# A change to a kernel

A Trainium2 kernel in Tile for eight cores. Each change is traced through the code before it is run; then its result is given, and at the end why.

## The reference

~~~python
import numpy as np
import jax
import jax.numpy as jnp
def _softmax(x, axis=-1):
    return jax.nn.softmax(x, axis=axis)
def _gelu(x):
    return jax.nn.gelu(x, approximate=True)
def _silu(x):
    return jax.nn.silu(x)
def _sigmoid(x):
    return jax.nn.sigmoid(x)
def _layernorm(x, axis=-1, eps=1e-05):
    m = jnp.mean(x, axis=axis, keepdims=True)
    v = jnp.var(x, axis=axis, keepdims=True)
    return (x - m) / jnp.sqrt(v + eps)
def _scatter_add(tgt, idx, src, axis=0):
    return tgt.at[idx].add(src)
def _segment_sum(src, seg, n):
    return jax.ops.segment_sum(src, seg, n)
kernel_name = 'mk_xattn_seq_d1_seqx_r2_543892'
def setup_float32(seed: int=0):
    np.random.seed(seed)
    _w = jnp.asarray
    def _rec_inputs():
        import jax
        import jax.numpy as jnp
        _rk = jax.random.key(0)
        x = -0.0001548 + 1 * jax.random.normal(jax.random.fold_in(_rk, 1), (2, 1024, 640), jnp.float32)
        _lenS = 1024 - jax.random.randint(jax.random.fold_in(_rk, 7), (2,), 0, max(1, 1024 // 4) + 1, jnp.int32)
        _lenS2 = 2048 - jax.random.randint(jax.random.fold_in(_rk, 8), (2,), 0, max(1, 2048 // 4) + 1, jnp.int32)
        _ctx_768P = jax.random.normal(jax.random.fold_in(_rk, 11), (2, 16, 384), jnp.float32)
        _ctx_768c = jax.random.dirichlet(jax.random.fold_in(_rk, 511), 0.3 * jnp.ones((16,), jnp.float32), (2, 2048))
        _ctx_768t = jnp.einsum('bsk,bkd->bsd', _ctx_768c, _ctx_768P)
        _ctx_768t = _ctx_768t * jax.lax.rsqrt(jnp.mean(jnp.square(_ctx_768t)) + 1e-12) * 0.953939
        ctx_768 = 0.00141353 + 0.998943 * (_ctx_768t + 0.3 * jax.random.normal(jax.random.fold_in(_rk, 611), (2, 2048, 384), jnp.float32))
        return (x, ctx_768)
    x, ctx_768 = _rec_inputs()
    def _L0_xattn_setup():
        import jax, jax.numpy as jnp
        import numpy as np
        HEADS = 8
        NUM_TOKENS = 4
        CROSS_ATTENTION_DIM = 384
        def _mha(q, k, v, heads=HEADS):
            B, Sq, H = q.shape
            Sk = k.shape[1]
            d = H // heads
            qh = q.reshape(B, Sq, heads, d).transpose(0, 2, 1, 3)
            kh = k.reshape(B, Sk, heads, d).transpose(0, 2, 1, 3)
            vh = v.reshape(B, Sk, heads, d).transpose(0, 2, 1, 3)
            scores = jnp.einsum('bhqd,bhkd->bhqk', qh, kh) * jnp.asarray(d, q.dtype) ** (-0.5)
            probs = jax.nn.softmax(scores, axis=-1)
            out = jnp.einsum('bhqk,bhkd->bhqd', probs, vh)
            return out.transpose(0, 2, 1, 3).reshape(B, Sq, H)
        key = jax.random.key(0)
        ks = jax.random.split(key, 10)
        B, S, H, CAD, T = (4, 512, 640, CROSS_ATTENTION_DIM, NUM_TOKENS)
        sc = 0.02
        return {'hidden_states': jax.random.normal(ks[0], (B, S, H), jnp.float32), 'encoder_hidden_states': jax.random.normal(ks[1], (B, 77 + T, CAD), jnp.float32), 'Wq': jax.random.normal(ks[2], (H, H), jnp.float32) * sc, 'Wk': jax.random.normal(ks[3], (CAD, H), jnp.float32) * sc, 'Wv': jax.random.normal(ks[4], (CAD, H), jnp.float32) * sc, 'Wq_ca': jax.random.normal(ks[5], (T, H), jnp.float32) * sc, 'Wk_ca': jax.random.normal(ks[6], (CAD, H), jnp.float32) * sc, 'Wv_ca': jax.random.normal(ks[7], (CAD, H), jnp.float32) * sc, 'Wout': jax.random.normal(ks[8], (H, H), jnp.float32) * sc, 'b_out': jnp.zeros((H,), jnp.float32)}
    _L0_xattn_all = _L0_xattn_setup()
    _L0_xattn_in = {k: v for k, v in _L0_xattn_all.items() if k in ('Wq', 'Wk', 'Wv', 'Wq_ca', 'Wk_ca', 'Wv_ca', 'Wout', 'b_out')}
    del _L0_xattn_all
    return {'x': x, 'ctx_768': ctx_768, 'L0_xattn_Wq': _L0_xattn_in['Wq'], 'L0_xattn_Wk': _L0_xattn_in['Wk'], 'L0_xattn_Wv': _L0_xattn_in['Wv'], 'L0_xattn_Wq_ca': _L0_xattn_in['Wq_ca'], 'L0_xattn_Wk_ca': _L0_xattn_in['Wk_ca'], 'L0_xattn_Wv_ca': _L0_xattn_in['Wv_ca'], 'L0_xattn_Wout': _L0_xattn_in['Wout'], 'L0_xattn_b_out': _L0_xattn_in['b_out']}
def reference_float32(x, ctx_768, L0_xattn_Wq, L0_xattn_Wk, L0_xattn_Wv, L0_xattn_Wq_ca, L0_xattn_Wk_ca, L0_xattn_Wv_ca, L0_xattn_Wout, L0_xattn_b_out):
    import jax
    import jax.numpy as jnp
    def _L0_xattn_ref(hidden_states, encoder_hidden_states, Wq, Wk, Wv, Wq_ca, Wk_ca, Wv_ca, Wout, b_out):
        import jax, jax.numpy as jnp
        import numpy as np
        HEADS = 8
        NUM_TOKENS = 4
        CROSS_ATTENTION_DIM = 384
        def _mha(q, k, v, heads=HEADS):
            B, Sq, H = q.shape
            Sk = k.shape[1]
            d = H // heads
            qh = q.reshape(B, Sq, heads, d).transpose(0, 2, 1, 3)
            kh = k.reshape(B, Sk, heads, d).transpose(0, 2, 1, 3)
            vh = v.reshape(B, Sk, heads, d).transpose(0, 2, 1, 3)
            scores = jnp.einsum('bhqd,bhkd->bhqk', qh, kh) * jnp.asarray(d, q.dtype) ** (-0.5)
            probs = jax.nn.softmax(scores, axis=-1)
            out = jnp.einsum('bhqk,bhkd->bhqd', probs, vh)
            return out.transpose(0, 2, 1, 3).reshape(B, Sq, H)
        residual = hidden_states
        unet_size = residual.shape[1]
        end_pos = encoder_hidden_states.shape[1] - NUM_TOKENS
        enc = encoder_hidden_states[:, :end_pos, :]
        ca = encoder_hidden_states[:, end_pos:, :]
        query = hidden_states @ Wq
        keyt = enc @ Wk
        valt = enc @ Wv
        hs = _mha(query, keyt, valt)
        ca_q1 = jnp.einsum('btc,th->bch', ca, Wq_ca)
        indices = np.linspace(0, CROSS_ATTENTION_DIM - 1, unet_size).astype(np.int64)
        ca_q1 = ca_q1[:, indices, :]
        ca_hs1 = _mha(ca_q1, residual, residual)
        ca_q2 = ca_hs1 @ Wq
        ca_k2 = ca @ Wk_ca
        ca_v2 = ca @ Wv_ca
        ca_hs2 = _mha(ca_q2, ca_k2, ca_v2)
        out = hs + ca_hs2
        out = out @ Wout + b_out
        out = out + residual
        return out
    x = _L0_xattn_ref(x, ctx_768, L0_xattn_Wq, L0_xattn_Wk, L0_xattn_Wv, L0_xattn_Wq_ca, L0_xattn_Wk_ca, L0_xattn_Wv_ca, L0_xattn_Wout, L0_xattn_b_out)
    return x
_drawn_inputs = setup_float32
def setup_float32(seed=0):
    import zlib
    import numpy as np
    out = dict(_drawn_inputs(seed))
    spreads = {'L0_xattn_b_out': (0.0, 0.1)}
    factors = {'L0_xattn_Wq': 8.0, 'L0_xattn_Wk': 8.0, 'L0_xattn_Wq_ca': 8.0, 'L0_xattn_Wk_ca': 8.0}
    for name, (base, spread) in spreads.items():
        noise = np.random.default_rng([zlib.crc32(name.encode()), seed]).standard_normal(out[name].shape)
        drawn = base * np.exp(spread * noise) if base else spread * noise
        out[name] = jnp.asarray(drawn.astype(out[name].dtype))
    for name, factor in factors.items():
        out[name] = (out[name] * factor).astype(out[name].dtype)
    return out
def setup_inputs():
    return {k: jnp.asarray(v).astype(jnp.bfloat16) for k, v in setup_float32(0).items()}
def reference(**inputs):
    out = reference_float32(**{k: v.astype(jnp.float32) for k, v in inputs.items()})
    return jax.tree.map(lambda v: v.astype(jnp.bfloat16), out)
~~~

## The kernel

This version passes the check below.

~~~python
from contextlib import ExitStack
import ml_dtypes
import numpy as np
from concourse import bass, mybir
from concourse.libnrt import (
    PhysicalAddress,
    get_dma_mask_from_physical,
    logical_to_physical_core_id,
)
BF = mybir.dt.bfloat16
F32 = mybir.dt.float32
I32 = mybir.dt.int32
AF = mybir.ActivationFunctionType
ALU = mybir.AluOpType
AX = mybir.AxisListType
POOL = mybir.EngineType.Pool
SP = mybir.EngineType.SP
SHIFT = 48.0
U = 99
NK = 2044
ISC = 80.0 ** -0.5
def input_shard_spec():
    return {
        "x": ("core_a", None, None),
        "ctx_768": ("core_a", None, None),
        "L0_xattn_Wk": (None, ("core_b", "hbm")),
        "L0_xattn_Wv": (None, ("core_b", "hbm")),
    }
def _consts():
    hd = np.arange(640)
    m = (hd[:, None] // 80 == np.arange(8)[None, :]).astype(np.float32)
    mask_hd = m.reshape(5, 128, 8).transpose(1, 0, 2).reshape(128, 40)
    p = np.arange(128)
    mask_g = ((p[:, None] % 32) // 4 == np.arange(8)[None, :]).astype(np.float32)
    rep = np.zeros((128, 128), np.float32)
    rep[:4] = p[None, :] % 4 == np.arange(4)[:, None]
    ident = np.eye(128, dtype=np.float32)
    cst = np.concatenate([ident, rep, mask_hd, mask_g], axis=1).astype(ml_dtypes.bfloat16)
    idx = np.linspace(0, 383, 1024).astype(np.int64)
    e = np.zeros((4, U, 256), np.float32)
    for j in range(4):
        for r in range(256):
            e[j, idx[256 * j + r] - 95 * j, r] = 1.0
    return cst, e.astype(ml_dtypes.bfloat16)
def _peer(arm, rank):
    chip = arm.logical - arm.logical % 8
    phys = logical_to_physical_core_id(chip + rank, arm.node_id_4)
    pa = PhysicalAddress.from_phys(phys, node_id=arm.node_id_4)
    mask = get_dma_mask_from_physical(int(arm) % 128, phys)
    return pa, mask
CH = ((0, 128), (128, 64), (192, 32), (224, 32))
OFF = (0, 0, 0, 32)
NC = len(CH)
L_MIN, L_MAX = 1e-24, 1e30
NCHK = 27
def kernel(tc, ins, outs):
    nc = tc.nc
    out = outs[0]
    x = ins["x"][0]
    ctx = ins["ctx_768"][0]
    Wq, Wk, Wv = ins["L0_xattn_Wq"], ins["L0_xattn_Wk"], ins["L0_xattn_Wv"]
    Wqca, Wkca, Wvca = ins["L0_xattn_Wq_ca"], ins["L0_xattn_Wk_ca"], ins["L0_xattn_Wv_ca"]
    Wout, bout = ins["L0_xattn_Wout"], ins["L0_xattn_b_out"]
    cst_np, e_np = _consts()
    cst_d = nc.inline_tensor(cst_np, name="cst_tab")
    e_d = nc.inline_tensor(e_np, name="e_tab")
    groups = [list(range(8))]
    ENG = {
        mybir.EngineType.PE, mybir.EngineType.Activation, mybir.EngineType.DVE,
        mybir.EngineType.SP, mybir.EngineType.Pool,
    }
    with (
        tc.tile_pool(name="w", bufs=1) as wp,
        tc.tile_pool(name="pt", bufs=4) as ptp,
        tc.tile_pool(name="tmp", bufs=2) as tp,
        tc.tile_pool(name="ps", bufs=2, space=bass.MemoryType.PSUM) as ps,
        tc.tile_pool(name="po", bufs=2, space=bass.MemoryType.PSUM) as po,
        tc.tile_pool(name="pm", bufs=2, space=bass.MemoryType.PSUM) as pm,
        tc.manual_schedule(engines=ENG),
    ):
        def w(name, shape, dt=BF):
            return wp.tile(shape, dt, name=name)
        cst = w("cst", [128, 304])
        ident = cst[:, 0:128]
        rep = cst[0:4, 128:256]
        mhd = cst[:, 256:296].rearrange("p (k h) -> p k h", h=8)
        mg = cst[:, 296:304]
        wqca = w("wqca", [4, 640])
        wql = w("wql", [128, 5, 160])
        wkv = w("wkv", [128, 3, 2, 160])
        wqf = w("wqf", [128, 5, 640])
        wkca = w("wkca", [128, 3, 640])
        wvca = w("wvca", [128, 3, 640])
        wo = w("wo", [128, 5, 640])
        xT = w("xT", [128, 5, 1024])
        cT = w("cT", [128, 3, 2048])
        xa = w("xa", [128, 8, 8, 81])
        ca4 = w("ca4", [4, U])
        esel = w("esel", [U, 256])
        KVn = w("KVn", [128, 2, 16, 2, 128])
        QT = w("QT", [128, 2, 4, 256])
        KT = w("KT", [128, 16, 2, 128])
        P1 = w("P1", [128, 8, 800 + 32])
        warm = w("warm", [128, 512])
        def stile():
            return ps.tile([128, 2, 512], F32, name="s")
        def otile():
            return po.tile([128, 512], F32, name="o")
        def mtile():
            return pm.tile([128, 512], F32, name="m")
        flip = [0]
        def stt():
            flip[0] ^= 1
            return otile() if flip[0] else mtile()
        kq = lambda t: t.rearrange("(k p) n -> p k n", p=128)
        Vt = lambda kt, h, kk: KVn[:kk, 1, kt, h, 0:81]
        nc.vector.memset(warm[:], 0.0)
        nc.vector.memset(QT[64:128].rearrange("p h d q -> p (h d q)").bitcast(F32), 0.0)
        nc.vector.memset(KT[64:128, 0:4].rearrange("p k h q -> p (k h q)").bitcast(F32), 0.0)
        jP = nc.gpsimd.partition_id() % 4
        nc.gpsimd.dma_start(out=ca4[:], in_=ctx[NK:NK + 4, bass.ds(jP * 95, U)])
        nc.gpsimd.dma_start(out=cst[:], in_=cst_d[:, :])
        nc.gpsimd.dma_start(out=wqca[:], in_=Wqca[:, :])
        jA = nc.scalar.partition_id() % 4
        nc.scalar.dma_start(out=wql[:], in_=kq(Wq[:, :])[:, :, bass.ds(jA * 160, 160)])
        for i in range(4):
            nc.sync.dma_start_transpose(out=xT[:, :, i * 256:(i + 1) * 256], in_=x[i * 256:(i + 1) * 256, :])
        def ld_ctx(eng, i):
            eng.dma_start_transpose(out=cT[:, :, i * 512:(i + 1) * 512], in_=ctx[i * 512:(i + 1) * 512, :])
        nc.scalar.dma_start(out=wkv[:, :, 0, :], in_=kq(Wk[:, :]))
        nc.scalar.dma_start(out=wkv[:, :, 1, :], in_=kq(Wv[:, :]))
        for i in range(4):
            ld_ctx(nc.sync, i)
        nc.vector.memset(KVn[:, 1, :, :, 80:81], 1.0)
        chk = w("chk", [128, NCHK], F32)
        nc.vector.memset(chk[:], 1.0)
        onef = w("onef", [128, 1], F32)
        nc.vector.memset(onef[:], 1.0)
        junk = w("junk", [128, 1120])
        nc.gpsimd.memset(KVn[:, 0, 4:16, :, 80:128], 0.0)
        nc.gpsimd.memset(P1[:, :, 792:832], 0.0)
        nc.gpsimd.memset(xa[:, :, :, 80:81], 1.0)
        outr0 = w("outr0", [128, 8, 640])
        outrb = w("outrb", [128, 8, 640])
        outr = [outr0[:], outrb[0:64], outrb[64:96], outrb[96:128]]
        v2bd = w("v2bd", [128, 8, 80])
        p2e = w("p2e", [128, 256])
        hsr = [w(f"hsr{c}", [128, 4, 160]) for c in range(NC)]
        nc.gpsimd.memset(v2bd[:].rearrange("p h d -> p (h d)").bitcast(F32), 0.0)
        nc.gpsimd.memset(p2e[:].bitcast(F32), 0.0)
        for c in range(1, NC):
            nc.gpsimd.memset(hsr[c][:].rearrange("p j n -> p (j n)").bitcast(F32), 0.0)
        hTs = [w(f"hT{c}", [128, 5, max(nr, 64)]) for c, (lo, nr) in enumerate(CH)]
        for c in (2, 3):
            nc.gpsimd.memset(hTs[c][:].rearrange("p k q -> p (k q)").bitcast(F32), 0.0)
        mw = mtile()
        for i in range(9):
            nc.tensor.matmul(mw[:], lhsT=warm[:, 0:128], rhs=warm[:], start=True, stop=True)
        def q_piece(i):
            m = stt()
            for h in range(2):
                for k in range(5):
                    nc.tensor.matmul(
                        m[:80, h * 256:h * 256 + 256], lhsT=wql[:, k, h * 80:h * 80 + 80],
                        rhs=xT[:, k, i * 256:(i + 1) * 256], start=k == 0, stop=k == 4,
                    )
            nc.vector.tensor_copy(
                out=QT[:80, :, i, :], in_=m[:80, :].rearrange("p (h q) -> p h q", h=2)
            )
        q_piece(0)
        q_piece(1)
        wbd = w("wbd", [128, 5, 8, 4])
        t0 = pm.tile([128, 5, 4], BF, name="m")
        for k in range(5):
            nc.tensor.transpose(t0[:, k, :], wqca[:, k * 128:(k + 1) * 128], ident[0:4, 0:4])
        nc.vector.tensor_tensor(
            wbd[:], t0[:].unsqueeze(2).broadcast_to([128, 5, 8, 4]),
            mhd.unsqueeze(3).broadcast_to([128, 5, 8, 4]), op=ALU.mult,
        )
        cab = w("cab", [128, 8, U])
        m = mtile()
        nc.tensor.matmul(m[:, 0:U], lhsT=rep, rhs=ca4[:], start=True, stop=True)
        nc.vector.tensor_tensor(
            cab[:], m[:, 0:U].unsqueeze(1).broadcast_to([128, 8, U]),
            mg.unsqueeze(2).broadcast_to([128, 8, U]), op=ALU.mult,
        )
        q_piece(2)
        q_piece(3)
        G = w("G", [128, 256])
        m = mtile()
        for k in range(5):
            for i in range(4):
                nc.tensor.matmul(
                    m[32 * i:32 * i + 32, 0:256], lhsT=wbd[:, k, :, :].rearrange("p h t -> p (h t)"),
                    rhs=xT[:, k, i * 256:(i + 1) * 256], start=k == 0, stop=k == 4,
                    tile_position=(0, 32 * i),
                )
        nc.vector.tensor_copy(out=G[:], in_=m[:, 0:256])
        def b_scores(sub, n, g):
            st = stile()
            for i in (2 * g, 2 * g + 1):
                nc.tensor.matmul(
                    st[:, i % 2, 0:4 * U], lhsT=G[32 * i:32 * i + 32, sub * 128:sub * 128 + 128],
                    rhs=cab[32 * i:32 * i + 32, 4 * n:4 * n + 4, :].rearrange("p h u -> p (h u)"),
                    start=True, stop=True, tile_position=(32 * i, 0),
                )
            nc.scalar.activation(
                out=P1[:, 4 * g:4 * g + 4, :].rearrange("p (i s) f -> p i s f", s=2)[
                    :, :, sub, 4 * n * U:4 * n * U + 4 * U],
                in_=st[:, :, 0:4 * U], func=AF.Exp, scale=ISC,
            )
        def k_direct(h):
            m = stt()
            for k in range(3):
                nc.tensor.matmul(
                    m[:80, :], lhsT=wkv[:, k, 0, h * 80:h * 80 + 80], rhs=cT[:, k, 0:512],
                    start=k == 0, stop=k == 2,
                )
            nc.vector.tensor_copy(out=KT[:80, 0:4, h, :], in_=m[:80, :].rearrange("p (k q) -> p k q", k=4))
        def v_pair(kt):
            m = stt()
            for i in range(2):
                for k in range(3):
                    nc.tensor.matmul(
                        m[:, i * 160:i * 160 + 160], lhsT=cT[:, k, (kt + i) * 128:(kt + i + 1) * 128],
                        rhs=wkv[:, k, 1, :], start=k == 0, stop=k == 2,
                    )
            nc.vector.tensor_copy(
                out=KVn[:, 1, kt:kt + 2, :, 0:80], in_=m[:, 0:320].rearrange("p (k h d) -> p k h d", k=2, h=2)
            )
        def kv_tile(kt):
            m = stt() if kt < 8 else mtile()
            for k in range(3):
                nc.tensor.matmul(
                    m[:, 0:320], lhsT=cT[:, k, kt * 128:(kt + 1) * 128],
                    rhs=wkv[:, k, :, :].rearrange("p a n -> p (a n)"), start=k == 0, stop=k == 2,
                )
            nc.vector.tensor_copy(
                out=KVn[:, :, kt, :, 0:80], in_=m[:, 0:320].rearrange("p (a h d) -> p a h d", a=2, h=2)
            )
        def kt_tr(n):
            nc.sync.dma_start_transpose(
                out=KT[:, 4 * n:4 * n + 4, :, :].rearrange("p k h q -> p (k h) q"),
                in_=KVn[:, 0, 4 * n:4 * n + 4, :, :].rearrange("p k h d -> p (k h d)"),
            )
        k_direct(0)
        b_scores(0, 0, 0)
        b_scores(0, 0, 1)
        k_direct(1)
        b_scores(0, 1, 0)
        v_pair(0)
        b_scores(0, 1, 1)
        v_pair(2)
        b_scores(1, 0, 0)
        kv_tile(4)
        b_scores(1, 0, 1)
        kv_tile(5)
        b_scores(1, 1, 0)
        kv_tile(6)
        b_scores(1, 1, 1)
        kv_tile(7)
        kt_tr(1)
        car = w("car", [128, 3, 8, 4])
        nc.gpsimd.tensor_copy(out=car[:], in_=cT[:, :, NK:NK + 4].unsqueeze(2).broadcast_to([128, 3, 8, 4]))
        hsf = w("hsf", [128, 8, 1280])
        outf = w("outf", [128, 8, 1280])
        xn = hsf[:, 0:4, :].rearrange("p k n -> p (k n)").rearrange("p (k n) -> p k n", n=640)
        for g in range(2):
            nc.gpsimd.dma_start(
                out=xn[:, 4 * g:4 * g + 4, :],
                in_=x[g * 512:(g + 1) * 512, :].rearrange("(k p) n -> p k n", p=128),
            )
        for g in range(8):
            nc.gpsimd.tensor_copy(out=xa[:, g, :, 0:80], in_=xn[:, g, :].rearrange("p (h d) -> p h d", d=80))
        nc.gpsimd.dma_start(out=esel[:], in_=e_d[bass.ds(jP, 1), :, :].rearrange("a u r -> (a u) r"))
        xb0 = w("xb0", [128, 640], F32)
        xb1 = w("xb1", [128, 2, 320], F32)
        xo0 = w("xo0", [128, 640])
        xo1 = w("xo1", [128, 2, 320])
        br0 = w("br0", [128, 640])
        br1 = w("br1", [128, 320])
        brow = bout[:].rearrange("(o n) -> o n", o=1)
        nc.gpsimd.dma_start(out=xo0[:], in_=x[bass.ds(jP * 256, 128), :])
        nc.gpsimd.dma_start(out=br0[:], in_=brow.broadcast_to([128, 640]))
        for n in range(2):
            nc.gpsimd.dma_start(
                out=xo1[64 * n:64 * n + 64, :, :],
                in_=x[bass.ds(jP * 256 + 128, 128), n * 320:n * 320 + 320].rearrange("(c p) n -> p c n", p=64),
            )
            nc.gpsimd.dma_start(
                out=br1[64 * n:64 * n + 64, :], in_=brow[:, n * 320:n * 320 + 320].broadcast_to([64, 320])
            )
        nc.gpsimd.tensor_tensor(xb0[:], xo0[:], br0[:], op=ALU.add)
        nc.gpsimd.tensor_tensor(xb1[:], xo1[:], br1[:].unsqueeze(1).broadcast_to([128, 2, 320]), op=ALU.add)
        c1 = w("c1", [128, 8, 80])
        r1 = chk[:, 16:24].unsqueeze(2)
        c1T = w("c1T", [128, 5, U])
        mx = w("mx", [U, 8, 1], F32)
        d2 = w("d2", [U, 8, 4], F32)
        sm = w("sm", [U, 8, 1], F32)
        p2 = w("p2", [U, 8, 4])
        q2T = w("q2T", [128, 5, U])
        k2bd = w("k2bd", [128, 5, 8, 4])
        fill = []
        def finite(src, rows, col):
            nc.vector.tensor_scalar(
                out=junk[:rows, 0:src.free_size()], in0=src, scalar1=0.0, scalar2=1.0, op0=ALU.mult, op1=ALU.add,
                accum_out=chk[:rows, col:col + 1],
            )
        def b_av(n):
            o = mtile()
            o4 = o[:, 0:324].rearrange("p (h d) -> p h d", d=81)
            for h in range(4):
                def one(h=h):
                    for kt in range(8):
                        hh = 4 * n + h
                        nc.tensor.matmul(
                            o4[:, h, :], lhsT=P1[:, kt, hh * U:hh * U + 128], rhs=xa[:, kt, hh, :],
                            start=kt == 0, stop=kt == 7,
                        )
                yield one
            def ev():
                nc.vector.reciprocal(r1[:U, 4 * n:4 * n + 4, :], o4[:U, :, 80:81])
                nc.vector.tensor_tensor(
                    c1[:U, 4 * n:4 * n + 4, :], o4[:U, :, 0:80],
                    r1[:U, 4 * n:4 * n + 4, :].broadcast_to([U, 4, 80]), op=ALU.mult,
                )
            ev()
        def b_late():
            yield from b_av(0)
            yield from b_av(1)
            def k2():
                o = mtile()
                o5 = o[:, 0:20].rearrange("p (m u) -> p m u", u=4)
                for m in range(5):
                    for k in range(3):
                        nc.tensor.matmul(
                            o5[:, m, :], lhsT=wkca[:, k, m * 128:(m + 1) * 128], rhs=cT[:, k, NK:NK + 4],
                            start=k == 0, stop=k == 2,
                        )
                nc.vector.tensor_tensor(
                    k2bd[:], o5.unsqueeze(2).broadcast_to([128, 5, 8, 4]),
                    mhd.unsqueeze(3).broadcast_to([128, 5, 8, 4]), op=ALU.mult,
                )
            yield k2
            def v2(n):
                o = mtile()
                for k in range(3):
                    nc.tensor.matmul(
                        o[:32, 0:320], lhsT=car[:, k, :, :].rearrange("p h t -> p (h t)"),
                        rhs=wvca[:, k, n * 320:(n + 1) * 320], start=k == 0, stop=k == 2,
                    )
                nc.vector.tensor_tensor(
                    v2bd[:32, 4 * n:4 * n + 4, :], o[:32, 0:320].rearrange("p (h d) -> p h d", d=80),
                    mg[:32, 4 * n:4 * n + 4].unsqueeze(2).broadcast_to([32, 4, 80]), op=ALU.mult,
                )
            yield lambda: v2(0)
            yield lambda: v2(1)
            def tr():
                c1f = c1[:U].rearrange("p h d -> p (h d)")
                finite(c1f, U, 24)
                t1 = pm.tile([128, 5, 100], BF, name="m")
                for k in range(5):
                    nc.tensor.transpose(t1[:, k, 0:U], c1f[:, k * 128:(k + 1) * 128], ident[:U, :U])
                nc.vector.tensor_copy(out=c1T[:], in_=t1[:, :, 0:U])
            yield tr
            o = mtile()
            o5 = o[:, 0:5 * U].rearrange("p (m u) -> p m u", u=U)
            for m in range(5):
                def q2(m=m):
                    for k in range(5):
                        nc.tensor.matmul(
                            o5[:, m, :], lhsT=wqf[:, k, m * 128:(m + 1) * 128], rhs=c1T[:, k, :],
                            start=k == 0, stop=k == 4,
                        )
                yield q2
            nc.vector.tensor_copy(out=q2T[:], in_=o5)
            def sc2():
                o = mtile()
                for m in range(5):
                    nc.tensor.matmul(
                        o[:U, 0:32], lhsT=q2T[:, m, :], rhs=k2bd[:, m, :, :].rearrange("p h t -> p (h t)"),
                        start=m == 0, stop=m == 4,
                    )
                sc = o[:U, 0:32].rearrange("p (h t) -> p h t", t=4)
                nc.vector.reduce_max(mx[:], sc, axis=AX.X)
                nc.vector.tensor_tensor(d2[:], sc, mx[:].broadcast_to([U, 8, 4]), op=ALU.subtract)
                nc.scalar.activation(out=d2[:], in_=d2[:], func=AF.Exp, scale=ISC)
                nc.vector.reduce_sum(sm[:], d2[:], axis=AX.X)
                nc.vector.reciprocal(sm[:], sm[:])
                nc.vector.tensor_tensor(p2[:], d2[:], sm[:].broadcast_to([U, 8, 4]), op=ALU.mult)
                return p2
            box = []
            yield lambda: box.append(sc2())
            def ex():
                o = mtile()
                nc.tensor.matmul(
                    o[:32, 0:256], lhsT=box[0][:].rearrange("p h t -> p (h t)"), rhs=esel[:], start=True, stop=True
                )
                nc.vector.tensor_copy(out=p2e[:32], in_=o[:32, 0:256])
            yield ex
        ngrp = [nr * 4 // 128 for lo, nr in CH]
        g0 = [sum(ngrp[:c]) for c in range(NC)]
        HS = w("HS", [128, 8, 160])
        hsn = [HS[:, g0[c]:g0[c] + ngrp[c], :] for c in range(NC)]
        def send_hs(cc, c):
            nr = CH[c][1]
            g = 128 // nr
            for arm in tc.SwitchCoreId([POOL], n=256):
                r = arm.logical % 8
                b0, jj = r - r % 4, r % 4
                for d in range(4):
                    pa, mask = _peer(arm, b0 + d)
                    cc.remote_dma(
                        hsr[c][:nr, jj, :], hsn[c][nr * (d % g):nr * (d % g) + nr, d // g, :], remote_sem=cc.sems[c],
                        pid=pa.pnc, routing_id=pa.rid, dma_engine_mask=mask,
                    )
        def wait_hs(cc, c):
            for arm in tc.SwitchCoreId([POOL], n=256):
                r = arm.logical % 8
                tot = sum(bin(_peer(arm, r - r % 4 + q)[1]).count("1") for q in range(4))
                cc.wait_inc(cc.sems[c], tot, acquire=[hsr[c][:CH[c][1]]])
        def send_res(cc, c, res):
            nr = CH[c][1]
            for arm in tc.SwitchCoreId([POOL], n=256):
                r = arm.logical % 8
                pa, mask = _peer(arm, 0)
                if c == 0:
                    parts = [(outr[c][:, r, :], res[:])]
                else:
                    parts = [
                        (outr[c][:, r, n * 320:n * 320 + 320], res[64 * n + OFF[c]:64 * n + OFF[c] + nr, :])
                        for n in range(2)
                    ]
                for dst, src in parts:
                    cc.remote_dma(
                        dst, src, remote_sem=cc.sems[NC + c],
                        pid=pa.pnc, routing_id=pa.rid, dma_engine_mask=mask,
                    )
        def store(cc, c):
            lo, nr = CH[c]
            ov = out[:, :, :].rearrange("b (d q) n -> q (b d) n", d=4)[lo:lo + nr]
            k = (2, 2, 4, 8)[c]
            for arm in tc.SwitchCoreId([POOL, SP], n=256):
                if arm.logical % 8 == 0:
                    tot = sum(bin(_peer(arm, q)[1]).count("1") for q in range(8)) * (1 if c == 0 else 2)
                    cc.wait_inc(cc.sems[NC + c], tot, acquire=[outr[c]])
                    for q in range(0, 8, k):
                        nc.sync.dma_start(out=ov[:, q:q + k, :], in_=outr[c][:, q:q + k, :])
        def out_proj(cc, c):
            lo, nr = CH[c]
            hr = hsr[c][:].rearrange("p j n -> p (j n)")
            v2f = v2bd[:].rearrange("p h d -> p (h d)")
            hT = hTs[c]
            of = OFF[c]
            res = w(f"res{c}", [128, 640 if c == 0 else 320])
            def trs(a, b):
                mt = mtile()
                for m in range(a, b):
                    oo = mt[:, (m - a) * nr:(m - a) * nr + nr]
                    nc.tensor.matmul(oo, lhsT=hr[:, m * 128:(m + 1) * 128], rhs=ident[:, :nr], start=True, stop=False)
                    nc.tensor.matmul(
                        oo, lhsT=v2f[:, m * 128:(m + 1) * 128], rhs=p2e[:, lo:lo + nr], start=False, stop=True,
                    )
                nc.vector.tensor_copy(
                    out=hT[:, a:b, of:of + nr], in_=mt[:, 0:(b - a) * nr].rearrange("p (m q) -> p m q", q=nr)
                )
            if c == 0:
                yield lambda: trs(0, 4)
                yield lambda: trs(4, 5)
                for n in range(2):
                    def mm(n=n):
                        mt = mtile()
                        for k in range(5):
                            nc.tensor.matmul(
                                mt[:, 0:320], lhsT=hT[:, k, :], rhs=wo[:, k, n * 320:(n + 1) * 320],
                                start=k == 0, stop=k == 4,
                            )
                        nc.vector.tensor_tensor(
                            res[:, n * 320:(n + 1) * 320], mt[:, 0:320], xb0[:, n * 320:(n + 1) * 320], op=ALU.add
                        )
                    yield mm
            else:
                yield lambda: trs(0, 5)
                def mm():
                    mt = mtile()
                    for k in range(5):
                        for n in range(2):
                            nc.tensor.matmul(
                                mt[64 * n:64 * n + 64, 0:320], lhsT=hT[:, k, :],
                                rhs=wo[:, k, n * 320:(n + 1) * 320], start=k == 0, stop=k == 4,
                                tile_position=(0, 64 * n),
                            )
                    nc.vector.tensor_tensor(res[:], mt[:, 0:320], xb1[:, min(c - 1, 1), :], op=ALU.add)
                yield mm
            yield lambda: send_res(cc, c, res)
        steps = [(c, i) for c, (lo, nr) in enumerate(CH) for i in range(16 * nr // 128)]
        NS = len(steps)
        acc = {}
        def scores(i):
            c, t = steps[i]
            lo, nr = CH[c]
            kp = 128 // nr
            s = stile()
            sf = s[:].rearrange("p a n -> p (a n)")
            for a in range(kp):
                for h in range(2):
                    o0 = (a * 2 + h) * 4 * nr
                    nc.tensor.matmul(
                        sf[:, o0:o0 + 4 * nr], lhsT=KT[:, kp * t + a, h, :], rhs=QT[:, h, :, lo:lo + nr],
                        start=True, stop=True,
                    )
            P = ptp.tile([128, 1024], BF, name="P")
            nc.scalar.activation(out=P[:], in_=sf, func=AF.Exp, scale=ISC, bias=-SHIFT)
            return P
        def av(i, P):
            c, t = steps[i]
            nr = CH[c][1]
            kp = 128 // nr
            ng = ngrp[c]
            if t == 0:
                if c == 0:
                    acc[c] = [otile()[:, 0:324].rearrange("p (g e) -> p g e", e=81) for h in range(2)]
                else:
                    o = otile()[:, 0:2 * ng * 81].rearrange("p (h g e) -> p h g e", h=2, e=81)
                    acc[c] = o
            for a in range(kp):
                kt = kp * t + a
                kk = 128 if kt < 15 else 124
                for h in range(2):
                    for g in range(ng):
                        o0 = (a * 2 + h) * 4 * nr + g * 128
                        o = acc[c][h][:, g, :] if c == 0 else acc[c][:, h, g, :]
                        nc.tensor.matmul(
                            o, lhsT=P[:kk, o0:o0 + 128], rhs=Vt(kt, h, kk),
                            start=kt == 0 and g == 0 and (h == 0 or c == 0), stop=kt == 15, skip_group_check=True,
                        )
        def evac(c):
            ng = ngrp[c]
            hv = hsn[c].rearrange("p g (h d) -> p h g d", h=2)
            rc = chk[:, 2 * g0[c]:2 * g0[c] + 2 * ng].rearrange("p (h g o) -> p h g o", h=2, o=1)
            for h in range(2 if c == 0 else 1):
                sl = slice(h, h + 1) if c == 0 else slice(0, 2)
                o = acc[c][h].unsqueeze(1) if c == 0 else acc[c]
                nc.vector.reciprocal(rc[:, sl], o[:, :, :, 80:81])
                nc.vector.tensor_tensor(
                    hv[:, sl], o[:, :, :, 0:80], rc[:, sl].broadcast_to([128, 1 if c == 0 else 2, ng, 80]),
                    op=ALU.mult,
                )
        def kv23():
            for kt in range(8, 16):
                yield lambda kt=kt: kv_tile(kt)
                if kt == 11:
                    kt_tr(2)
            kt_tr(3)
            nc.sync.dma_start(out=wkca[:], in_=kq(Wkca[:, :]))
            nc.sync.dma_start(out=wvca[:], in_=kq(Wvca[:, :]))
            nc.sync.dma_start(out=wqf[:], in_=kq(Wq[:, :]))
            nc.sync.dma_start(out=wo[:], in_=kq(Wout[:, :]))
        cnt = w("cnt", [128, 1], F32)
        flr = w("flr", [128, 8], F32)
        flag = w("flag", [1, 1], I32)
        def flag_send(cc):
            t1 = w("t1", [128, NCHK], F32)
            t2 = w("t2", [128, NCHK], F32)
            finite(HS[:, 7:8, :].rearrange("p g n -> p (g n)"), 128, 26)
            nc.vector.tensor_scalar(
                out=t1[:], in0=chk[:], scalar1=1.0 / L_MAX, scalar2=None, op0=ALU.is_ge,
            )
            nc.vector.scalar_tensor_tensor(
                out=t2[:], in0=chk[:], scalar=1.0 / L_MIN, in1=t1[:], op0=ALU.is_le, op1=ALU.mult, accum_out=cnt[:],
            )
            cc.remote_dma_broadcast_einops(flr[:], cnt[:], remote_sem=cc.sems[2 * NC], repeat="R p f -> S p (R f)")
            cc.wait_inc(cc.sems[2 * NC], 16, acquire=[flr[:]])
        def flag_load():
            m = mtile()
            nc.tensor.matmul(m[0:1, 0:8], lhsT=onef[:], rhs=flr[:], start=True, stop=True)
            tot = w("tot", [1, 1], F32)
            nc.vector.reduce_sum(tot[:], m[0:1, 0:8], axis=AX.X)
            nc.vector.tensor_scalar(
                out=flag[:], in0=tot[:], scalar1=NCHK * 1024 - 0.5, scalar2=None, op0=ALU.is_lt,
            )
            return nc.values_load(flag[0:1, 0:1], min_val=0, max_val=1)
        def fallback(cc):
            pid = nc.vector.partition_id()
            jF = nc.sync.partition_id() % 4
            xf_ = xT[:].rearrange("p k n -> p (k n)")
            hsx = xf_[:, 0:1280].rearrange("p (c g n) -> p c g n", c=2, g=4)
            resf = xf_[:, 1280:2560].rearrange("p (c n) -> p c n", c=2)
            dg = xf_[:, 2560:3584].rearrange("p (q n) -> p q n", q=8)
            xf = xf_[:, 3584:4224]
            ones = xf_[:, 4224:4352]
            nc.vector.memset(ones, 1.0)
            m8 = w("m8", [128, 8], F32)
            mb = w("mb", [128, 8])
            mf = w("mf", [128, 8], F32)
            def neg_diag(n, rows):
                nc.vector.tensor_scalar(
                    out=mb[:rows, 0:n], in0=m8[:rows, 0:n], scalar1=-1.0, scalar2=None, op0=ALU.mult,
                )
                nc.vector.tensor_copy(out=mf[:rows, 0:n], in_=mb[:rows, 0:n])
                for q in range(n):
                    nc.vector.tensor_scalar(
                        out=dg[:rows, q, :rows], in0=ident[:rows, :rows], scalar1=mf[:rows, q:q + 1],
                        scalar2=None, op0=ALU.mult,
                    )
            m4 = w("m4", [128, 4], F32)
            for c in range(2):
                lo = 128 * c
                for h in range(2):
                    for d in range(4):
                        for n in range(4):
                            m = mtile()
                            nc.tensor.matmul(
                                m[:], lhsT=QT[:, h, d, lo:lo + 128], rhs=KT[:, 4 * n:4 * n + 4, h, :],
                                start=True, stop=True,
                            )
                            nc.vector.reduce_max(m4[:, n:n + 1], m[:, 0:512 if n < 3 else 508], axis=AX.X)
                        nc.vector.reduce_max(m8[:, 4 * h + d:4 * h + d + 1], m4[:], axis=AX.X)
                neg_diag(8, 128)
                oh = [otile()[:, 0:324].rearrange("p (g e) -> p g e", e=81) for h in range(2)]
                for kt in range(16):
                    kk = 128 if kt < 15 else 124
                    st = stile()
                    for h in range(2):
                        nc.tensor.matmul(
                            st[:, h, :], lhsT=KT[:, kt, h, :], rhs=QT[:, h, :, lo:lo + 128], start=True, stop=False,
                        )
                        nc.tensor.matmul(
                            st[:, h, :], lhsT=ones, rhs=dg[:, 4 * h:4 * h + 4, :], start=False, stop=True,
                        )
                    P = ptp.tile([128, 2, 512], BF, name="P")
                    nc.scalar.activation(out=P[:kk], in_=st[:kk], func=AF.Exp, scale=ISC)
                    for h in range(2):
                        for d in range(4):
                            nc.tensor.matmul(
                                oh[h][:, d, :], lhsT=P[:kk, h, d * 128:d * 128 + 128], rhs=Vt(kt, h, kk),
                                start=kt == 0 and d == 0, stop=kt == 15, skip_group_check=True,
                            )
                hv = hsx[:, c, :, :].rearrange("p g (h d) -> p h g d", h=2)
                for h in range(2):
                    nc.vector.reciprocal(chk[:, 0:4].unsqueeze(2), oh[h][:, :, 80:81])
                    nc.vector.tensor_tensor(
                        hv[:, h], oh[h][:, :, 0:80], chk[:, 0:4].unsqueeze(2).broadcast_to([128, 4, 80]), op=ALU.mult,
                    )
            for n in range(2):
                for h in range(4):
                    hh = 4 * n + h
                    st = [stile() for _ in range(2)]
                    for i in range(4):
                        nc.tensor.matmul(
                            st[i // 2][:U, i % 2, 0:256], lhsT=cab[32 * i:32 * i + 32, hh, :],
                            rhs=G[32 * i:32 * i + 32, :], start=True, stop=True, tile_position=(32 * i, 0),
                        )
                    for q in range(2):
                        nc.vector.reduce_max(m4[:U, q:q + 1], st[q][:U, :, 0:256], axis=AX.XY)
                    nc.vector.reduce_max(m8[:U, hh:hh + 1], m4[:U, 0:2], axis=AX.X)
            neg_diag(8, U)
            for n in range(2):
                for sub in range(2):
                    for g in range(2):
                        st = stile()
                        for i in (2 * g, 2 * g + 1):
                            nc.tensor.matmul(
                                st[:, i % 2, 0:4 * U], lhsT=ones[:U], rhs=dg[:U, 4 * n:4 * n + 4, :U],
                                start=True, stop=False,
                            )
                            nc.tensor.matmul(
                                st[:, i % 2, 0:4 * U], lhsT=G[32 * i:32 * i + 32, sub * 128:sub * 128 + 128],
                                rhs=cab[32 * i:32 * i + 32, 4 * n:4 * n + 4, :].rearrange("p h u -> p (h u)"),
                                start=False, stop=True, tile_position=(32 * i, 0),
                            )
                        nc.scalar.activation(
                            out=P1[:, 4 * g:4 * g + 4, :].rearrange("p (i s) f -> p i s f", s=2)[
                                :, :, sub, 4 * n * U:4 * n * U + 4 * U],
                            in_=st[:, :, 0:4 * U], func=AF.Exp, scale=ISC,
                        )
            drain(b_late())
            cc.remote_dma_broadcast_einops(
                hsf[:], xf_[:, 0:1280], remote_sem=cc.sems[2 * NC + 1], repeat="R p f -> S p R f"
            )
            cc.wait_inc(cc.sems[2 * NC + 1], 16, acquire=[hsf[:]])
            hf = hsf[:].rearrange("p r (u n) -> p (r u) n", n=160)
            for c in range(2):
                nc.sync.dma_start(out=xf, in_=x[bass.ds(jF * 256 + 128 * c, 128), :])
                for jj in range(4):
                    nc.vector.tensor_copy(
                        out=hsr[0][:, jj, :].unsqueeze(1),
                        in_=hf[:, bass.ds((pid // 4) * 32 + (pid % 4) + (8 * jj + 4 * c), 1), :],
                    )
                hr = hsr[0][:].rearrange("p j n -> p (j n)")
                v2f = v2bd[:].rearrange("p h d -> p (h d)")
                for m in range(5):
                    mt = mtile()
                    nc.tensor.matmul(
                        mt[:, 0:128], lhsT=hr[:, m * 128:(m + 1) * 128], rhs=ident, start=True, stop=False,
                    )
                    nc.tensor.matmul(
                        mt[:, 0:128], lhsT=v2f[:, m * 128:(m + 1) * 128], rhs=p2e[:, 128 * c:128 * c + 128],
                        start=False, stop=True,
                    )
                    nc.vector.tensor_copy(out=hTs[0][:, m, :], in_=mt[:, 0:128])
                nc.vector.tensor_tensor(xb0[:], xf, br0[:], op=ALU.add)
                for n in range(2):
                    mt = mtile()
                    for k in range(5):
                        nc.tensor.matmul(
                            mt[:, 0:320], lhsT=hTs[0][:, k, :], rhs=wo[:, k, n * 320:(n + 1) * 320],
                            start=k == 0, stop=k == 4,
                        )
                    nc.vector.tensor_tensor(
                        resf[:, c, n * 320:(n + 1) * 320], mt[:, 0:320], xb0[:, n * 320:(n + 1) * 320], op=ALU.add
                    )
            cc.remote_dma_broadcast_einops(
                outf[:], xf_[:, 1280:2560], remote_sem=cc.sems[2 * NC + 2], repeat="R p f -> S p R f"
            )
            cc.wait_inc(cc.sems[2 * NC + 2], 16, acquire=[outf[:]])
            ov = out[:, :, :].rearrange("b (d c p) n -> c p (b d) n", d=4, c=2)
            for c in range(2):
                nc.sync.dma_start(out=ov[c], in_=outf[:, :, c * 640:c * 640 + 640])
        def keep_warm(n):
            mt = mtile()
            for _ in range(n):
                nc.tensor.matmul(mt[:], lhsT=warm[:, 0:128], rhs=warm[:], start=True, stop=True)
        def pull(g):
            for f in g:
                f()
                return True
            return False
        def drain(g):
            while pull(g):
                pass
        gb = b_late()
        kg = kv23()
        fillers = [(0, 960, kg)] * 8 + [(4, 0, kg)]
        fillers += [(5, 648, gb)] * 8 + [(11, 200, gb)] + [(11, 960, gb)] * 2 + [(13, 495, gb)]
        fillers += [(14, 495, gb)] * 5 + [(17, 200, gb), (18, 256, gb)]
        with ExitStack() as es:
            cc = None
            og = {}
            Ps = {0: scores(0), 1: scores(1)}
            for i in range(NS):
                c, t = steps[i]
                if i == 5:
                    cc = es.enter_context(tc.collective(
                        replica_groups=groups, sems=2 * NC + 3,
                        shared_outs=[*[q[:CH[e][1]] for e, q in enumerate(hsr)], *outr, flr[:], hsf[:], outf[:]],
                    ))
                    og = {q: out_proj(cc, q) for q in range(NC)}
                if i + 2 < NS:
                    Ps[i + 2] = scores(i + 2)
                av(i, Ps.pop(i))
                if t == 16 * CH[c][1] // 128 - 1:
                    evac(c)
                    send_hs(cc, c)
                used = 0
                while fillers and used < 1200 and fillers[0][0] <= i:
                    e, k, g = fillers.pop(0)
                    pull(g)
                    used += k
                if i == 18:
                    drain(gb)
                    wait_hs(cc, 0)
                if i in (19, 20):
                    pull(og[0])
                    pull(og[0])
                    if i == 20:
                        drain(og[0])
                if i == 22:
                    store(cc, 0)
                if i == 28:
                    finite(HS[:, 0:7, :].rearrange("p g n -> p (g n)"), 128, 25)
                if i == 26:
                    wait_hs(cc, 1)
                if i in (27, 28):
                    pull(og[1])
                    if i == 28:
                        drain(og[1])
                if i == 30:
                    wait_hs(cc, 2)
                    pull(og[2])
                if i == 31:
                    store(cc, 1)
            flag_send(cc)
            drain(og[2])
            wait_hs(cc, 3)
            keep_warm(2)
            pull(og[3])
            keep_warm(1)
            drain(og[3])
            fv = flag_load()
            store(cc, 2)
            store(cc, 3)
            with tc.If(fv > 0):
                fallback(cc)
~~~

## The check

Each version is built for the chip and then run in the instruction-level simulator with its race detector on. The run must end, and the outputs must be finite and agree with the reference within bounds. A version can fail by a data race, a semaphore race, a deadlock, NaN or inf, wrong values, a read of memory that it has not written, or a refusal by the build. The simulator fills memory that was never written with NaN and refuses most reads of bytes that still belong to an earlier tile. Tile gives a tile its slot at its first write; tiles of one tag take their slots in the order in which the code first writes them, while other ready work may be reordered; a deadlock over slots is found when the kernel is built. The race detector takes semaphore waits and drains, with what follows from them, as order. Queue order serves between TensorE's matmuls and transposes, except in the row-tile case below; on another engine it does not order a compute instruction's write after an earlier compute instruction's read, whatever the distance. It also counts as data races, when nothing orders them, two engines on one PSUM bank and 32-partition quadrant, reads included; two matmuls from different row tiles of one tiling mode into one bank and quadrant; and two Pool instructions in which different Q7 cores both read or both write the same 16 partitions, the cores being counted from each operand's start partition. A wait on an engine's compute instruction covers its earlier compute instructions. Most reads of SBUF or PSUM bytes last written under another tensor's name are refused, padding included.

## Change 1, to the kernel above

~~~diff
--- before.py
+++ after.py
@@ -15,7 +15,7 @@
 AX = mybir.AxisListType
 POOL = mybir.EngineType.Pool
 SP = mybir.EngineType.SP
-SHIFT = 48.0
+SHIFT = 84.0
 U = 99
 NK = 2044
 ISC = 80.0 ** -0.5
~~~

### Trace

1. The diff has one hunk: `SHIFT = 48.0` becomes `84.0`. Its only user is `nc.scalar.activation(out=P[:], in_=sf, func=AF.Exp, scale=ISC, bias=-SHIFT)` in `scores`. No shape, tag, bank, semaphore or index changes. The values in `P`, `acc`, `chk[:, 0:16]` and `HS` change, and through `chk` the flag may change.

2. Is the shift mathematically neutral? `Vt` carries a ones column (`KVn[:, 1, :, :, 80:81]` set to 1.0), so numerator and column 80 scale by the same e^-84. `evac` takes the reciprocal of column 80 and multiplies. The shift cancels unless values underflow.

3. Sizes. Weights of 0.02 * 8 = 0.16 give q a deviation of about sqrt(640) * 0.16 = 4.05 and k about sqrt(384) * 0.16 = 3.1, so scaled scores have a deviation near 12.7. A row maximum over 2044 keys is typically 30 to 45, and lower for weak rows. At maximum 15 the sum is about e^-69 = 1e-30, a normal fp32 and bf16 number with a reciprocal of 1e30. Underflow to zero needs a row maximum below about -3. With 2044 keys, each with its own noise, that is very unlikely. No inf is expected.

4. Does the guard fire? `flag_send` counts `chk` between 1/L_MAX = 1e-30 and 1/L_MIN = 1e24. A sum below 1e-24 = e^-55.3 fails, so with 84 any row whose log-sum is under 28.7 fails. Among 16384 rows and heads some will. The full count is 27 * 128 * 8 = 27648 and the flag tests below 27647.5, so one row suffices. `flr` is broadcast, so all eight cores get the same total and take `fallback` together. The verdict now rests on that branch.

5. Fallback, first attention. `m8[:, 4h+d]` is the maximum over four 512-wide matmuls, the last cut to 508, so the four ca tokens are excluded. `neg_diag` rounds -max to bf16, spreads it on a diagonal, and `ones` times `dg[:, 4h:4h+4, :]` adds it to each query column. Since numerator and denominator share the rounded value it cancels. `oh` uses two `o` slots and `st` two `s` slots; `m` is separate, so no slot is needed by its own holder.

6. Does the scratch in `xT` overlap? Ranges are 0:1280, 1280:2560, 2560:3584, 3584:4224 and 4224:4352 of 5120, disjoint and under xT's own name. `hsx` is written for c 0..1, g 0..3 and h 0..1, so all 1280 columns exist before the broadcast.

7. Second attention. Row-tiled maxima go to `st[i // 2][:U, i % 2, 0:256]`: four matmuls, four banks, so no two row tiles share one. In the exp pass, `ones[:U]` (K = 99, full rows) starts a bank and the row tile at (32i, 0) adds to it. Is that a row-tile conflict? The check names two different row tiles of one tiling mode; here the modes differ, and the next i uses the other bank. The Trainium skill (TensorE) says matmuls start and complete in program order. It closes, with some residue.

8. `drain(b_late())` rewrites c1, v2bd and p2e, with c1 and p2e from fresh P1. P1's zero padding at 792:832 is untouched, since writes end at 8 * 99 = 792.

9. Gather index: `(pid // 4) * 32 + (pid % 4) + (8 * jj + 4 * c)` equals sender (4b + jj) * 8 plus u = 4c + d, the layout of `hsx`. First trip pid 0: 0, 8, 16, 24; last, pid 7, c 1: 39, 47, 55, 63. All lie within 64.

10. Do remote writes collide? `hsf` doubles as `xn`, but its readers (the `xa` copies) precede `tc.collective`, which lists `hsf[:]` in `shared_outs`. `outf` has no earlier user. Semaphores 2*NC+1 and 2*NC+2 are unused elsewhere, wait 16 as the flag's does, and fit in 2*NC+3. `hsr[0]` is rewritten locally after `wait_hs(cc, 0)` and after its PE readers, which Tile tracks.

11. Output: `ov` maps row d*256 + c*128 + p to `outf[:, :, c*640:...]`, matching `resf`. The earlier stores are on the same sync engine, and Tile tracks the overwrite of `out`. All cores store, unlike core 0 alone in `store`; whether `out` is per core is not printed. It appears as each core's own `outs[0]`.

12. Weighing: the shift stays finite and drives the run into the fallback, whose max-subtracted arithmetic is right and whose buffers and semaphores are consistent. The riskiest access is the full-row plus row-tile accumulation in one bank, closed by the differing tiling modes. The forecast is a pass by way of the fallback; the remaining doubt is a race that only this branch would show.

Verdict before the run: it passes the check (chance of passing: 77 in 100).

### Result

The version passed the check.

## Why change 1 passed

A near version produced NaN or inf:

~~~text
concourse.bass_interp.WorkerFailure: Worker process crashed during simulation: 1 (exit code 1), 2 (exit code 1), 3 (exit code 1), 4 (exit code 1), 5 (exit code 1), 6 (exit code 1), 7 (exit code 1), 8 (exit code 1)
Worker 1 raised bass_rust.NonfiniteError: chk_154 has 40960 nonfinite elements, 100%
(The other workers' errors are in this exception's `raised`, and on stderr.)
~~~

From that version to this one:

~~~diff
--- before.py
+++ after.py
@@ -16,5 +16,5 @@
 POOL = mybir.EngineType.Pool
 SP = mybir.EngineType.SP
-SHIFT = 300.0
+SHIFT = 84.0
 U = 99
 NK = 2044
~~~

It holds because every first-attempt sum stays above zero. `scores` writes `P` with `bias=-SHIFT`, `av` sums it through the ones column, and `evac` runs `nc.vector.reciprocal(rc[:, sl], o[:, :, :, 80:81])` before any guard. The shift cancels between numerator and column 80, provided that sum does not underflow. With `SHIFT = 84.0`, an exponential falls below the smallest normal fp32 or bf16 (about e^-87.3) only where the scaled score is below about -3.3, so a row would need every key there.

At 300 a term needs a scaled score above roughly 207 to survive in the bf16 `P` even as a subnormal. The estimated score deviation is about 12.7, so every sum is 0 and every reciprocal inf. The message fits: `chk` holds 128 * 27 = 3456 values, but in `evac(0)` the operand `rc` is broadcast to [128, 1, 4, 80] = 40960, all nonfinite. Chunk 1 gives the same count but comes later, so the pair is likely the chunk 0 multiply.

The rule comes from the code's arithmetic and the check's ban on nonfinite values. `L_MIN` is tested only in `flag_send`, and the fallback comes later still, both after `evac`, so they cannot prevent this stop. At 84, sums under 1e-24 are finite and merely raise the flag; that the fallback ran is likely, not shown.

On a chip. No chip run of this version is shown, and a pass in the simulator leaves that open.

The trace in hindsight. Step 3 decided it: zero sums need a row maximum below about -3 (about -9 where bf16 subnormals are kept, so its bound is on the safe side), so no inf; step 4 then sent small sums to the fallback. Recounted: 4.05 * 3.1 gives about 12.6, 84 - 55.3 = 28.7, 27 * 128 * 8 = 27648 against 27647.5, and indices up to 63.

Step 3's typical maxima and step 4's "some will" are estimates; step 11 guessed that `out` is each core's own. The pass settles that no sum reached zero. It settles the doubts of steps 7 and 11 only if the branch ran, which no printed message shows. Step 12 named the row-tile accumulation as riskiest, while the near version broke at the reciprocal that steps 2 and 3 had closed.

To carry over. When a constant softmax shift changes, compare the lowest plausible row maximum minus the shift with about -87, and check whether the reciprocal comes before the guard. If the guard is meant to fire, trace the fallback as well.
